# A change to a kernel

A Trainium2 kernel in raw Bass. Each change is traced through the code before it is run; then its result is given, and at the end why.

## The inputs

From the reference program:

~~~python
kernel_name = 'mk_conv_seq_d2_conv_nchw512_5059f5'
~~~

The reference program's inputs, by name, type and shape:

~~~text
x: float32 [8, 512, 128, 128]
L0_conv_w_down: float32 [256, 2, 3, 3]
L0_conv_w_conv: float32 [8, 2]
L0_conv_w_up: float32 [512]
L1_conv_bias: float32 [512]
L1_conv_up_filter: float32 [12]
L1_conv_down_filter: float32 [12]
~~~

## The kernel

This version passes the check below. Parts that the changes do not touch are left out, as marked.

~~~python
from contextlib import ExitStack
import numpy as np
import concourse.bass as bass
from concourse import mybir
ALU = mybir.AluOpType
ACT = mybir.ActivationFunctionType
AX = mybir.AxisListType
F32 = mybir.dt.float32
P = 128
B, CH, H, W = 8, 512, 128, 128
C = CH // 2
CB = C // P
HO, WO = H // 2, W // 2
PX = HO * WO
TAPS = 2 * 3 * 3
K, N = 8, 2
KM_ITERS, EM_ITERS = 10, 10
EPS = 1e-6
FT = 12
UH, UW = 2 * H, 2 * W
SLOPE, GAIN = 0.2, 2.0 ** 0.5
QR = 16
NQ = HO // QR
IN_ROWS = 2 * QR + 1
V_ROWS = 9
T_ROWS = QR - V_ROWS
GR = P // B
G_PX = PX // GR
HALF = P // 2
T = 32
NT = P // T
UP_REACH = [(max(0, 2 * T * r - 5), min(UH, 2 * T * (r + 1) + 5)) for r in range(NT)]
DN_REACH = ((0, 67), (61, 128))
UNITS = B * CH // 2
LOWS = 4
def constants():
# ... lines 37 to 53 left out
    parts["lin"] = np.concatenate([lin, np.zeros((P - HO, H), np.float32)])
    assert (i0[1:-1] == np.repeat(np.arange(HO - 1), 2)).all() and f[0] == f[-1] == 0 and i0[-1] == HO - 1
    parts["lin_rest"] = np.broadcast_to(f[1:-1], (P, 2 * (WO - 1)))
    t = np.arange(FT)[None, :, None]
# ... lines 58 to 67 left out
def build(nc, x, w_down, w_conv, w_up, bias, up_filter, down_filter, consts, out):
    at = constants()[1]
    ctx = ExitStack()
    with ctx:
        def sb(name, shape, dt=F32):
            return ctx.enter_context(nc.sbuf_tensor(name, shape, dt))
        def sem(name):
            return ctx.enter_context(nc.semaphore(name))
        conv_dram = nc.dram_tensor("conv_dram", (B * C, PX), F32, kind="Internal").ap()
        mean_dram = nc.dram_tensor("mean_dram", (B, K, PX), F32, kind="Internal").ap()
        bank = [ctx.enter_context(nc.psum_tensor(f"bank{i}", [P, 512], F32)) for i in range(8)]
# ... lines 79 to 89 left out
        def const(name):
            a, b = at[name]
            return cst[:, a:b]
# ... lines 93 to 97 left out
        def convolution():
            with ExitStack() as own:
                def sb(name, shape, dt=F32):
                    return own.enter_context(nc.sbuf_tensor(name, shape, dt))
                def sem(name):
                    return own.enter_context(nc.semaphore(name))
# ... lines 104 to 115 left out
                UB = CB * NQ
                order = [(i, kh, kw) for i in range(2) for kh in (1, 0, 2) for kw in (1, 0, 2)]
                def conv_in(n, i, kh, kw, r0, r1):
                    c0 = (1, 0, 1)[kw]
                    return rows_in[n % 2][:, i, 2 * r0 + kh:2 * (r1 - 1) + kh + 1:2, c0:c0 + 2 * (63 if kw == 0 else 64) - 1:2]
                block = own.enter_context(nc.Block())
                @block.sync
                def _(sp):
                    sp.dma_start(cst[:], consts[:, 0:n_small]).then_inc(small_loaded, 16)
                    with nc.allow_non_contiguous_dma(reason="a few small weights"):
                        sp.dma_start(tap_w[:], w_down.rearrange("(b c) i h w -> c b (i h w)", b=CB)).then_inc(small_loaded, 16)
                    sp.dma_start(up_f[:], up_filter.rearrange("(o t) -> o t", o=1).to_broadcast([P, FT])).then_inc(small_loaded, 16)
                    sp.dma_start(down_f[:], down_filter.rearrange("(o t) -> o t", o=1).to_broadcast([P, FT])).then_inc(small_loaded, 16)
                    sp.dma_start(w_up_all[:], w_up.rearrange("(o t) -> o t", o=1).to_broadcast([P, CH])).then_inc(small_loaded, 16)
                    sp.dma_start(wc_all[:].rearrange("p k n -> p (k n)"), w_conv.rearrange("k n -> (k n)").rearrange("(o t) -> o t", o=1).to_broadcast([P, K * N])).then_inc(small_loaded, 16)
                    for b in range(B):
                        sp.dma_start(bias_all[:, b * CH:(b + 1) * CH], bias.rearrange("(o t) -> o t", o=1).to_broadcast([P, CH])).then_inc(small_loaded, 16)
                    sp.dma_start(taps[:], consts[:, n_small:n_small + 2 * FT * UH]).then_inc(taps_loaded, 16)
                    def load(b, n, wait):
                        cb, q = n // NQ, n % NQ
                        if wait is not None:
                            sp.wait_ge(v_done, wait)
                            sp.wait_ge(t_done, wait)
                        lo = 1 if q == 0 else 0
                        src = x[bass.ds(b, 1)] if not isinstance(b, int) else x[b:b + 1]
                        src = src.rearrange("o (b c i) h w -> (o b) c i h w", b=CB, i=2)[cb]
                        sp.dma_start(rows_in[n % 2][:, :, lo:, :],
                                     src[:, :, 2 * QR * q - 1 + lo:2 * QR * (q + 1), :]).then_inc(in_loaded[n % 2], 16)
                    for n in range(UB):
                        load(0, n, n - 1 if n >= 2 else None)
                    with sp.Fori(1, B) as b:
                        for n in range(UB):
                            load(b, n, UB * b + n - 1)
                @block.vector
                def _(v):
                    v.memset(ones[:], 1.0).then_inc(ready, 1)
                    v.wait_ge(small_loaded, 16 * (6 + B))
                    v.tensor_tensor(diag[:], ident[:, None, :].to_broadcast([P, CB * TAPS, P]),
                                    tap_w[:].rearrange("p b t -> p (b t)")[:, :, None].to_broadcast([P, CB * TAPS, P]),
                                    ALU.mult).then_inc(diag_ready, 1)
                    v.wait_ge(taps_loaded, 16)
                    v.tensor_scalar(up_f[:], up_f[:], 2.0, None, ALU.mult).then_inc(ready, 1)
                    v.wait_ge(ready, 2)
                    n = 2
                    for t in range(FT):
                        for mat, f, k in ((up_t[:], up_f, 0), (down_t[:].rearrange("p j o -> p (j o)"), down_f, 1)):
                            where = taps[:, (k * FT + t) * UH:(k * FT + t + 1) * UH]
                            if t == 0:
                                v.tensor_scalar(mat, where, f[:, t:t + 1], None, ALU.mult).then_inc(ready, 1)
                            else:
                                v.wait_ge(ready, n - 1)
                                v.scalar_tensor_tensor(out=mat, in0=where, scalar=f[:, t:t + 1], in1=mat,
                                                       op0=ALU.mult, op1=ALU.add).then_inc(ready, 1)
                            n += 1
                    def unit(b, n, first):
                        cb, q = n // NQ, n % NQ
                        v.wait_ge(in_loaded[n % 2], 16 * (n // 2 + 1) if first else (16 * (UB // 2)) * b + 16 * (n // 2 + 1))
                        if not (first and n < 2):
                            v.wait_ge(conv_stored[n % 2], 16 * (n // 2) if first else (16 * (UB // 2)) * b + 16 * (n // 2))
                        for s, (i, kh, kw) in enumerate(order):
                            r0 = 1 if (q == 0 and kh == 0) else 0
                            dst = conv[n % 2][:, r0:V_ROWS, (1 if kw == 0 else 0):]
                            w = tap_w[:, cb, (i * 3 + kh) * 3 + kw:(i * 3 + kh) * 3 + kw + 1]
                            src = conv_in(n, i, kh, kw, r0, V_ROWS)
                            last = s == TAPS - 1
                            if s == 0:
                                ins = v.tensor_scalar(dst, src, w, None, ALU.mult)
                            else:
                                v.wait_ge(vec_step, (TAPS - 1) * n + s if first else (TAPS - 1) * UB * b + ((TAPS - 1) * n + s))
                                ins = v.scalar_tensor_tensor(out=dst, in0=src, scalar=w, in1=dst, op0=ALU.mult, op1=ALU.add)
                            ins.then_inc(v_done if last else vec_step, 1)
                    for n in range(UB):
                        unit(0, n, True)
                    with v.Fori(1, B) as b:
                        for n in range(UB):
                            unit(b, n, False)
                @block.tensor
                def _(pe):
                    pe.wait_ge(diag_ready, 1)
                    def unit(b, n, first):
                        cb = n // NQ
                        pe.wait_ge(in_loaded[n % 2], 16 * (n // 2 + 1) if first else (16 * (UB // 2)) * b + 16 * (n // 2 + 1))
                        if not (first and n < 2):
                            pe.wait_ge(t_copied, n - 1 if first else UB * b + (n - 1))
                        acc = bank[n % 2][:, 0:T_ROWS * WO].rearrange("p (r w) -> p r w", r=T_ROWS)
                        for s, (i, kh, kw) in enumerate(order):
                            mm = pe.matmul(acc[:, :, (1 if kw == 0 else 0):],
                                           diag[:, cb * TAPS + (i * 3 + kh) * 3 + kw, :],
                                           conv_in(n, i, kh, kw, V_ROWS, QR), start=(s == 0), stop=(s == TAPS - 1),
                                           skip_group_check=True)
                        mm.then_inc(t_done, 1)
                    for n in range(UB):
                        unit(0, n, True)
                    with pe.Fori(1, B) as b:
                        for n in range(UB):
                            unit(b, n, False)
                @block.scalar
                def _(act):
                    def unit(b, n, first):
                        cb, q = n // NQ, n % NQ
                        act.wait_ge(t_done, n + 1 if first else UB * b + (n + 1))
                        if not (first and n < 2):
                            act.wait_ge(conv_stored[n % 2], 16 * (n // 2) if first else (16 * (UB // 2)) * b + 16 * (n // 2))
                        nc.scalar.activation(conv[n % 2][:, V_ROWS:, :].rearrange("p r w -> p (r w)"),
                                             bank[n % 2][:, 0:T_ROWS * WO], ACT.Copy).then_inc(t_copied, 1)
                        act.wait_ge(t_copied, n + 1 if first else UB * b + (n + 1))
                        act.wait_ge(v_done, n + 1 if first else UB * b + (n + 1))
                        rows = conv_dram[cb * P:(cb + 1) * P] if first else conv_dram[bass.ds(C * b + cb * P, P)]
                        act.dma_start(rows[:, q * QR * WO:(q + 1) * QR * WO],
                                      conv[n % 2][:].rearrange("p r w -> p (r w)")).then_inc(conv_stored[n % 2], 16)
                    for n in range(UB):
                        unit(0, n, True)
                    with act.Fori(1, B) as b:
                        for n in range(UB):
                            unit(b, n, False)
                    for i in range(2):
                        act.wait_ge(conv_stored[i], 16 * B * UB // 2)
        def clusters(soh, sohn):
            with ExitStack() as own:
                def sb(name, shape, dt=F32):
                    return own.enter_context(nc.sbuf_tensor(name, shape, dt))
                def sem(name):
                    return own.enter_context(nc.semaphore(name))
                NB = PX // P
# ... lines 240 to 270 left out
                step = sem("step")
# ... lines 272 to 290 left out
                ITERS = KM_ITERS + 1
                STEPS = 11
                block = own.enter_context(nc.Block())
                @block.sync
                def _(sp):
                    for cb in range(CB):
                        sp.dma_start(xx[:, cb, :], conv_dram[cb * P:(cb + 1) * P]).then_inc(xx_loaded, 16)
# ... lines 298 to 300 left out
                    def chain(ins):
                        nonlocal n
                        n += 1
                        ins.then_inc(step, 1)
                        v.wait_ge(step, n)
# ... lines 306 to 329 left out
                        def chain_r(ins):
                            nonlocal m
                            m += 1
                            ins.then_inc(step, 1)
                            v.wait_ge(step, r * STEPS + (base + m))
# ... lines 335 to 376 left out
                    chain(v.tensor_tensor(same[:], same[:], const("before").rearrange("p (k j) -> p k j", k=K), ALU.mult))
# ... lines 378 to 435 left out
                def _(act):
                    for t in range(NB * CB // 4):
                        cb, b0 = t % CB, 4 * (t // CB)
                        act.wait_ge(tr_ready, t + 1)
                        nc.scalar.activation(xs_t[:, b0:b0 + 4, cb * P:(cb + 1) * P],
                                             bank[4 + t % 4][:].rearrange("p (t c) -> p t c", t=4), ACT.Copy).then_inc(tr_copied, 1)
                    for t in range(8):
                        act.wait_ge(cl_mm, t + 1)
                        nc.scalar.activation(cl[:, t * 512:(t + 1) * 512], bank[t % 2][0:K, :], ACT.Copy).then_inc(cl_copied, 1)
                    act.wait_ge(cl_mean, 1)
                    nc.scalar.activation(xs[0:K, 0, :], cl[:], ACT.Square, bias=cl_neg[:, 0:1],
                                         accum_out=spread[:, 0:1]).then_inc(cl_spread, 1)
        def cluster_means(sohn):
            with ExitStack() as own:
                def sb(name, shape, dt=F32):
                    return own.enter_context(nc.sbuf_tensor(name, shape, dt))
                def sem(name):
                    return own.enter_context(nc.semaphore(name))
# ... lines 454 to 459 left out
                T = PX // 512
                block = own.enter_context(nc.Block())
                @block.sync
                def _(sp):
                    for b in range(B):
                        if b >= 2:
                            sp.wait_ge(cm_mm, T * (b - 1))
                        sp.dma_start(xb[b % 2][:], conv_dram[b * C:(b + 1) * C].rearrange("(j c) p -> c j p", j=CB)).then_inc(xb_loaded[b % 2], 16)
                @block.tensor
                def _(pe):
                    for b in range(B):
                        pe.wait_ge(xb_loaded[b % 2], 16 * (b // 2 + 1))
                        for t in range(T):
                            u = b * T + t
                            if u >= 4:
                                pe.wait_ge(cm_copied, u - 3)
                            for j in range(CB):
                                mm = pe.matmul(bank[u % 4][0:K, :], sohn[:, j, :], xb[b % 2][:, j, t * 512:(t + 1) * 512],
                                               start=(j == 0), stop=(j == CB - 1))
                            mm.then_inc(cm_mm, 1)
                @block.scalar
                def _(act):
                    for b in range(B):
                        if b >= 2:
                            act.wait_ge(cm_stored[b % 2], 16 * (b // 2))
                        for t in range(T):
                            u = b * T + t
                            act.wait_ge(cm_mm, u + 1)
                            nc.scalar.activation(cm[b % 2][:, t * 512:(t + 1) * 512], bank[u % 4][0:K, :], ACT.Copy).then_inc(cm_copied, 1)
                        act.wait_ge(cm_copied, T * (b + 1))
                        act.dma_start(mean_dram[b], cm[b % 2][:]).then_inc(cm_stored[b % 2], 16)
                    for i in range(2):
                        act.wait_ge(cm_stored[i], 16 * B // 2)
        def mixture(soh):
            with ExitStack() as own:
                def sb(name, shape, dt=F32):
                    return own.enter_context(nc.sbuf_tensor(name, shape, dt))
                def sem(name):
                    return own.enter_context(nc.semaphore(name))
                NK = N * K
# ... lines 500 to 548 left out
                def _(sp):
                    for b in range(B):
                        sp.dma_start(data[b * GR:(b + 1) * GR], mean_dram[b].rearrange("k (g p) -> g k p", g=GR)).then_inc(data_loaded, 16)
                @block.vector
                def _(v):
                    n = 0
                    def chain(ins, wait=True):
                        nonlocal n
                        n += 1
                        ins.then_inc(step, 1)
                        if wait:
                            v.wait_ge(step, n)
# ... lines 561 to 576 left out
                    PER = 1 + (NK - N) + 3 + N + 4 + 8
                    with v.Fori(0, EM_ITERS) as r:
                        m = 0
                        def chain_r(ins, wait=True):
                            nonlocal m
                            m += 1
                            ins.then_inc(step, 1)
                            if wait:
                                v.wait_ge(step, r * PER + (base + m))
# ... lines 586 to 609 left out
                        for i in range(N):
                            for src, o in ((data, 0), (data2, NK)):
                                for k in range(K):
                                    v.tensor_tensor_reduce(out=scrap[:, k + K * (i if o == 0 else 1 - i), :],
                                                           in0=src[:, k, :], in1=resp[:, i, :], scale=1.0, scalar=0.0,
                                                           op0=ALU.mult, op1=ALU.add, accum_out=sums[:, o + i * K + k:o + i * K + k + 1]).then_inc(partial, 1)
                                v.wait_ge(partial, r * (4 * K + 1) + (2 * i + (o > 0) + 1) * K)
# ... lines 617 to 655 left out
                def _(pe):
                    pe.wait_ge(data_loaded, 16 * B)
                    pe.matmul(bank[0][:, 0:K], const("first_of_batch"), data[:, :, 0], start=True, stop=True)
                    pe.matmul(bank[0][:, K:NK], const("last_of_batch"), data[:, :, G_PX - 1], start=True, stop=True)
                    pe.wait_ge(moments, 1)
                    pe.matmul(bank[1][:, 0:K], const("same_batch"), sums[:, 0:K], start=True, stop=True).then_inc(moments_mm, 1)
                    pe.wait_ge(moments, 2)
                    pe.matmul(bank[2][:, 0:K], const("same_batch"), sums[:, K:2 * K], start=True, stop=True).then_inc(moments_mm, 1)
                    with pe.Fori(0, EM_ITERS) as r:
                        pe.wait_ge(partial, r * (4 * K + 1) + (4 * K + 1))
                        pe.matmul(bank[3][:, 0:2 * NK + N], const("same_batch"), sums[:], start=True, stop=True).then_inc(total, 1)
                    pe.wait_ge(y_ready, 1)
                    pe.transpose(bank[4][0:K, 0:P], y[:], ident)
                    for j in range(CB):
                        mm = pe.transpose(bank[5][0:K, j * P:(j + 1) * P], soh[:, j, :], ident)
                    mm.then_inc(yt_mm, 1)
                    pe.wait_ge(yb_ready, 1)
                    for b in range(B):
                        if b >= 2:
                            pe.wait_ge(gate_used, b - 1)
                        pe.matmul(bank[b % 2][:, 0:C], y_b[:, b, :], soh_t[:], start=True, stop=True).then_inc(gate_mm, 1)
                @block.scalar
                def _(act):
                    with act.Fori(0, EM_ITERS) as r:
                        act.wait_ge(params, r + 1)
                        nc.scalar.activation(lvar[:], var[:], ACT.Ln).then_inc(logs, 1)
                        nc.scalar.activation(lwts[:], wts[:], ACT.Ln).then_inc(logs, 1)
                        for k in range(K):
                            for i in range(N):
                                nc.scalar.activation(sq[:, i * K + k, :], data[:, k, :], ACT.Square,
                                                     bias=mu_neg[:, i * K + k:i * K + k + 1]).then_inc(squared, 1)
                        act.wait_ge(shifted, r + 1)
                        nc.scalar.activation(resp[:], maha[:], ACT.Exp).then_inc(expd, 1)
                    act.wait_ge(z_ready, 1)
                    nc.scalar.activation(y[:], z[:], ACT.Exp, scale=-1.0).then_inc(e_ready, 1)
        def resample():
            with ExitStack() as own:
                def sb(name, shape, dt=F32):
                    return own.enter_context(nc.sbuf_tensor(name, shape, dt))
                def sem(name):
                    return own.enter_context(nc.semaphore(name))
                img = [sb(f"img{i}", [P, 2, 2, W]) for i in range(2)]
                low = sb("low", [P, LOWS, WO])
                low_v = sb("low_v", [P, LOWS, WO])
                low_d = sb("low_d", [P, LOWS, WO - 1])
                low_f = sb("low_f", [P, LOWS, WO - 1, 2])
                lift = [sb(f"lift{i}", [P, LOWS, W]) for i in range(2)]
                x_sum = [sb(f"x_sum{i}", [P, 2, 2, W]) for i in range(2)]
                up1 = [sb(f"up1_{i}", [P, 2, 2, UH]) for i in range(2)]
                slope_t = [[sb(f"slope_t{e}_{i}", [P, 2 * UW]) for i in range(2)] for e in range(2)]
                leaky = [sb(f"leaky{i}", [P, 2, 2, 2, UW]) for i in range(2)]
                dn1 = [sb(f"dn1_{i}", [P, 2, 2, 2, H]) for i in range(2)]
                res = [sb(f"res{i}", [P, 4, W]) for i in range(2)]
                img_loaded = [sem(f"img_loaded{i}") for i in range(2)]
                low_loaded = sem("low_loaded")
                res_stored = [sem(f"res_stored{i}") for i in range(2)]
                biased = sem("biased")
                b1_mm = sem("b1_mm")
                b1_out = sem("b1_out")
                lift_step = sem("lift_step")
                lifted = sem("lifted")
                x_summed = sem("x_summed")
                padded = sem("padded")
                up_step = sem("up_step")
                u1_out0 = sem("u1_out0")
                u1_out1 = sem("u1_out1")
                slope_out = sem("slope_out")
                leaky_out = sem("leaky_out")
                d1_mm = sem("d1_mm")
                d1_out = sem("d1_out")
                d2_mm = sem("d2_mm")
                res_ready = sem("res_ready")
                u1_acc = bank[0:2]
                u2_acc = (bank[2:4], bank[4:6])
                d1_acc = bank[6:8]
                d2_acc = bank[1]
                b1_acc = bank[7][:, 0:LOWS * WO]
                images = x.rearrange("b c h w -> h (b c) w")
                results = out.rearrange("b c h w -> h (b c) w")
                lows = conv_dram.rearrange("c (h w) -> h c w", h=HO)
                ITEMS = ((1, 0), (2, 0, 0), (2, 1, 1), (2, 0, 1), (2, 1, 0), (1, 1))
                STEPS = 2 * len(ITEMS)
                PAIRS = UNITS // 2
                FIRST, LAST = -2, PAIRS + 2
                STEP = 4
                PE_STEP = 2
                LOOP0, LOOP1 = STEP, PAIRS - STEP
                def schedule(eng, slot, step=STEP):
                    for u in range(FIRST, LOOP0):
                        slot(u, 0, u)
                    with eng.Fori(LOOP0 // step, LOOP1 // step) as r:
                        for m in range(step):
                            slot(None, r, m)
                    for u in range(LOOP1, LAST + 1):
                        slot(u, 0, u)
                def has(u, lag):
                    return u is None or 0 <= u - lag < PAIRS
                def after(u, n):
                    return u is None or u >= n
                def cnt(u, r, m, k, per=1, of=1, step=STEP):
                    if u is not None:
                        return (u + k) // of * per
                    return r * (step // of * per) + (m + k) // of * per
                block = own.enter_context(nc.Block())
                @block.sync
                def _(sp):
                    def load_low(u, r, m):
                        g = cnt(u, r, m, 4, per=2)
                        done = cnt(u, r, m, 4, of=2)
                        if u is None:
                            g, done = sp.snap(g), sp.snap(done)
                        if after(u, -2):
                            sp.wait_ge(b1_mm, done)
                        sp.dma_start(low[0:HO], lows[:, bass.ds(g, LOWS), :] if u is None else lows[:, g:g + LOWS, :]).then_inc(low_loaded, 16)
                    def load_img(u, r, m):
                        p = m % 2
                        g = cnt(u, r, m, 2, per=4)
                        used = cnt(u, r, m, 1)
                        if u is None:
                            g, used = sp.snap(g), sp.snap(used)
                        if after(u, 0):
                            sp.wait_ge(x_summed, used)
                        sp.dma_start(img[p][:].rearrange("p e i w -> p (e i) w"),
                                     images[:, bass.ds(g, 4), :] if u is None else images[:, g:g + 4, :]).then_inc(img_loaded[p], 16)
                    def store(u, r, m):
                        p = (m - 3) % 2
                        g = (u - 3) * 4 if u is not None else sp.snap(r * (4 * STEP) + (m - 3) * 4)
                        sp.wait_ge(res_ready, cnt(u, r, m, -2))
                        sp.dma_start(results[:, bass.ds(g, 4), :] if u is None else results[:, g:g + 4, :], res[p][:]).then_inc(res_stored[p], 16)
                    def slot(u, r, m):
                        if has(u, -2):
                            load_img(u, r, m)
                        if m % 2 == 0 and has(u, -4):
                            load_low(u, r, m)
                        if has(u, 3):
                            store(u, r, m)
                    slot(-4, 0, -4)
                    schedule(sp, slot)
                    for i in range(2):
                        sp.wait_ge(res_stored[i], 16 * PAIRS // 2)
                @block.gpsimd
                def _(pool):
                    pool.wait_ge(small_loaded, 16)
                    weights = const("lin_rest").rearrange("p (w t) -> p w t", t=2)[:, None].to_broadcast([P, LOWS, WO - 1, 2])
                    def add_bias(u, r, m):
                        p = (m + 1) % 2
                        pool.wait_ge(img_loaded[p], cnt(u, r, m, 1 + 2, per=16, of=2))
                        g = cnt(u, r, m, 1, per=4)
                        bg = bias_all[:, bass.ds(g, 4)] if u is None else bias_all[:, g:g + 4]
                        pix = img[p][:].rearrange("p e i w -> p (e i) w")
                        nc.gpsimd.tensor_tensor(pix, pix, bg[:, :, None].to_broadcast([P, 4, W]), ALU.add).then_inc(biased, 1)
                    def widen(u, r, m):
                        dst = lift[(m // 2 + 1) % 2]
                        if after(u, 2):
                            pool.wait_ge(x_summed, cnt(u, r, m, 0))
                        pool.wait_ge(b1_out, cnt(u, r, m, 4, of=2))
                        nc.gpsimd.tensor_tensor(low_d[:], low_v[:, :, 1:WO], low_v[:, :, 0:WO - 1], ALU.subtract).then_inc(lift_step, 1)
                        nc.gpsimd.tensor_copy(dst[:, :, 0:W:W - 1], low_v[:, :, 0:WO:WO - 1]).then_inc(lift_step, 1)
                        pool.wait_ge(lift_step, cnt(u, r, m, 2, per=3, of=2) + 1)
                        nc.gpsimd.tensor_tensor(low_f[:], low_d[:, :, :, None].to_broadcast([P, LOWS, WO - 1, 2]), weights,
                                                ALU.mult).then_inc(lift_step, 1)
                        pool.wait_ge(lift_step, cnt(u, r, m, 2, per=3, of=2) + 3)
                        nc.gpsimd.tensor_tensor(dst[:, :, 1:W - 1].rearrange("p c (w t) -> p c w t", t=2), low_f[:],
                                                low_v[:, :, 0:WO - 1, None].to_broadcast([P, LOWS, WO - 1, 2]), ALU.add).then_inc(lifted, 1)
                    def slot(u, r, m):
                        if has(u, -1):
                            add_bias(u, r, m)
                        if m % 2 == 0 and has(u, -2):
                            widen(u, r, m)
                    schedule(pool, slot)
                @block.tensor
                def _(pe):
                    pe.wait_ge(ready, 2 + 2 * FT)
                    pe.wait_ge(padded, 1)
                    def down(acc, src, j, first):
                        a, b = DN_REACH[j]
                        return pe.matmul(acc[:, a:b], src, down_t[:, j, a:b], start=first, stop=False, skip_group_check=True)
                    def cols(c):
                        return slice(HALF * c, HALF * (c + 1))
                    def rise(acc, src, rt, first):
                        a, b = UP_REACH[rt]
                        for c in range(2):
                            mm = pe.matmul(acc[cols(c), a:b], src[:, cols(c)], up_t[T * rt:T * (rt + 1), a:b],
                                           start=first, stop=False, skip_group_check=True)
                        return mm
                    def first_down(e, p):
                        for j in range(2):
                            for i in range(2):
                                for k in range(2):
                                    for c in range(2):
                                        mm = down(d1_acc[e][cols(c), (2 * j + i) * H:(2 * j + i + 1) * H],
                                                  leaky[p][:, e, i, k, cols(2 * j + c)], k, j == i == k == 0)
                        mm.then_inc(d1_mm, 1)
                    def slot(u, r, m):
                        group = m % 2 == 0 and has(u, -2)
                        p = m % 2
                        used = set()
                        for t in range(STEPS if has(u, 0) or has(u, 1) else 0):
                            if t >= 2:
                                pe.wait_ge(up_step, cnt(u, r, m, 0, per=STEPS, step=PE_STEP) + (t - 1))
                            for rt in range(NT):
                                at = (t - 3 * rt) % STEPS
                                item, half = ITEMS[at // 2], at % 2
                                rows = slice(T * rt, T * (rt + 1))
                                if item[0] == 1 and has(u, 0):
                                    i = item[1]
                                    if not used & {(1, 0), (1, 1)}:
                                        pe.wait_ge(x_summed, cnt(u, r, m, 1, step=PE_STEP))
                                    if item not in used and i == 0 and after(u, 1):
                                        pe.wait_ge(u1_out0, cnt(u, r, m, 0, step=PE_STEP))
                                    if item not in used and i == 1 and after(u, 1):
                                        pe.wait_ge(u1_out1, cnt(u, r, m, 0, step=PE_STEP))
                                        if after(u, 4):
                                            pe.wait_ge(res_ready, cnt(u, r, m, -3, step=PE_STEP))
                                    mm = rise(u1_acc[i][:, half * UH:(half + 1) * UH], x_sum[p][rows, half, i, :], rt, item not in used)
                                    used.add(item)
                                if item[0] == 2 and has(u, 1):
                                    e, i = item[1:]
                                    if item not in used:
                                        if i == 0:
                                            pe.wait_ge(u1_out0, cnt(u, r, m, 0, step=PE_STEP))
                                        else:
                                            pe.wait_ge(u1_out1, cnt(u, r, m, 0, step=PE_STEP))
                                        if after(u, 2):
                                            pe.wait_ge(leaky_out, cnt(u, r, m, -2, per=4, step=PE_STEP) + (2 * e + i + 1))
                                    mm = rise(u2_acc[e][i][:, half * UW:(half + 1) * UW], up1[1 - p][rows, i, e, half * P:(half + 1) * P],
                                              rt, item not in used)
                                    used.add(item)
                            mm.then_inc(up_step, 1)
                        if group:
                            pe.wait_ge(low_loaded, cnt(u, r, m, 2 + 2, per=16, of=2, step=PE_STEP))
                            if after(u, 3):
                                pe.wait_ge(d1_out, cnt(u, r, m, -2, per=2, step=PE_STEP))
                            for c in range(2):
                                mm = pe.matmul(b1_acc[cols(c)], const("lin")[:, cols(c)], low[:].rearrange("p c w -> p (c w)"),
                                               start=True, stop=True)
                            mm.then_inc(b1_mm, 1)
                        if has(u, 2):
                            pe.wait_ge(leaky_out, cnt(u, r, m, -1, per=4, step=PE_STEP))
                            if after(u, 3):
                                pe.wait_ge(d1_out, cnt(u, r, m, -3, per=2, step=PE_STEP) + 1)
                            first_down(0, p)
                        if has(u, 3):
                            pe.wait_ge(d1_out, cnt(u, r, m, -2, per=2, step=PE_STEP))
                            if has(u, 0):
                                pe.wait_ge(u1_out1, cnt(u, r, m, 1, step=PE_STEP))
                            elif after(u, 4):
                                pe.wait_ge(res_ready, cnt(u, r, m, -3, step=PE_STEP))
                            for e in range(2):
                                for i in range(2):
                                    for j in range(2):
                                        for c in range(2):
                                            mm = down(d2_acc[cols(c), (2 * e + i) * W:(2 * e + i + 1) * W],
                                                      dn1[1 - p][:, e, j, i, cols(c)], j, e == i == j == 0)
                            mm.then_inc(d2_mm, 1)
                        if has(u, 2):
                            if after(u, 3):
                                pe.wait_ge(d1_out, cnt(u, r, m, -2, per=2, step=PE_STEP))
                            if group:
                                pe.wait_ge(b1_out, cnt(u, r, m, 4, of=2, step=PE_STEP))
                            first_down(1, p)
                    schedule(pe, slot, PE_STEP)
                @block.scalar
                def _(act):
                    def slope(u, r, m, e):
                        for i in range(2):
                            if after(u, 2):
                                act.wait_ge(leaky_out, cnt(u, r, m, -2, per=4) + (2 * e + i + 1))
                            nc.scalar.activation(slope_t[e][i][:], u2_acc[e][i][:], ACT.Copy, scale=SLOPE * GAIN).then_inc(slope_out, 1)
                    def slot(u, r, m):
                        p = m % 2
                        if has(u, 1):
                            act.wait_ge(up_step, cnt(u, r, m, 1, per=STEPS))
                            slope(u, r, m, 0)
                        if m % 2 == 0 and has(u, -2):
                            act.wait_ge(b1_mm, cnt(u, r, m, 4, of=2))
                            if after(u, 0):
                                act.wait_ge(lifted, cnt(u, r, m, 2, of=2))
                            nc.scalar.activation(low_v[:].rearrange("p c w -> p (c w)"), b1_acc, ACT.Copy).then_inc(b1_out, 1)
                        if has(u, 1):
                            slope(u, r, m, 1)
                        if has(u, 0):
                            act.wait_ge(up_step, cnt(u, r, m, 1, per=STEPS))
                            nc.scalar.activation(up1[p][:, 0].rearrange("p e h -> p (e h)"), u1_acc[0][:], ACT.Copy).then_inc(u1_out0, 1)
                        if has(u, 3):
                            act.wait_ge(d2_mm, cnt(u, r, m, -2))
                            if after(u, 5):
                                act.wait_ge(res_stored[1 - p], cnt(u, r, m, -3, per=16, of=2))
                            nc.scalar.activation(res[1 - p][:].rearrange("p i w -> p (i w)"), d2_acc[:], ACT.Copy).then_inc(res_ready, 1)
                        if has(u, 2):
                            for e in range(2):
                                act.wait_ge(d1_mm, cnt(u, r, m, -2, per=2) + (e + 1))
                                if e == 0 and after(u, 4):
                                    act.wait_ge(d2_mm, cnt(u, r, m, -3))
                                nc.scalar.activation(dn1[p][:, e].rearrange("p j i h -> p (j i h)"), d1_acc[e][:], ACT.Copy).then_inc(d1_out, 1)
                    schedule(act, slot)
                @block.vector
                def _(v):
                    v.memset(low[HO:P], 0.0).then_inc(padded, 1)
                    def slot(u, r, m):
                        if has(u, 0):
                            v.wait_ge(up_step, cnt(u, r, m, 1, per=STEPS))
                            v.tensor_copy(up1[m % 2][:, 1].rearrange("p e h -> p (e h)"), u1_acc[1][:]).then_inc(u1_out1, 1)
                        if has(u, 1):
                            if after(u, 3):
                                v.wait_ge(d1_mm, cnt(u, r, m, -2, per=2))
                            for e in range(2):
                                for i in range(2):
                                    v.wait_ge(slope_out, cnt(u, r, m, -1, per=4) + (2 * e + i + 1))
                                    v.scalar_tensor_tensor(out=leaky[1 - m % 2][:, e, i].rearrange("p k w -> p (k w)"), in0=u2_acc[e][i][:],
                                                           scalar=GAIN, in1=slope_t[e][i][:], op0=ALU.mult, op1=ALU.max).then_inc(leaky_out, 1)
                        if has(u, -1):
                            n = (m + 1) % STEP
                            v.wait_ge(lifted, cnt(u, r, m, 1 + 2, of=2))
                            v.wait_ge(biased, cnt(u, r, m, 2))
                            for e in range(2):
                                for i in range(2):
                                    c0 = cnt(u, r, m, 1, per=4) + (2 * e + i)
                                    cf = coef[:, bass.ds(c0, 1)] if u is None else coef[:, c0:c0 + 1]
                                    ins = v.scalar_tensor_tensor(out=x_sum[n % 2][:, e, i, :], in0=lift[n // 2][:, 2 * (n % 2) + e, :],
                                                                 scalar=cf, in1=img[n % 2][:, e, i, :], op0=ALU.mult, op1=ALU.add)
                            ins.then_inc(x_summed, 1)
                    schedule(v, slot)
        soh = sb("soh", [P, CB, K])
        sohn = sb("sohn", [P, CB, K])
        convolution()
        clusters(soh, sohn)
        cluster_means(sohn)
        mixture(soh)
        resample()
_NAMES = ["x", "L0_conv_w_down", "L0_conv_w_conv", "L0_conv_w_up", "L1_conv_bias", "L1_conv_up_filter", "L1_conv_down_filter"]
def kernel(**inputs):
    import concourse.bacc as _bacc
    from concourse.bass_utils import run_bass_kernel_spmd as _run
    nc = _bacc.Bacc("TRN2", target_bir_lowering=False, num_devices=1)
    arrays, args = {}, []
    for name in _NAMES:
        a = np.ascontiguousarray(inputs[name])
        arrays[f"in_{name}"] = a
        args.append(nc.dram_tensor(f"in_{name}", a.shape, mybir.dt.from_np(a.dtype), kind="ExternalInput").ap())
    a = constants()[0]
    arrays["in_consts"] = a
    args.append(nc.dram_tensor("in_consts", a.shape, F32, kind="ExternalInput").ap())
    out = nc.dram_tensor("out_0", (B, CH, H, W), F32, kind="ExternalOutput").ap()
    build(nc, *args, out)
    r = _run(nc, [arrays], core_ids=[0])
    return r.results[0]["out_0"]
~~~

## The check

Each version is built for the chip and then run in the instruction-level simulator with its race detector on. The run must end, and the outputs must be finite and agree with the reference within bounds. A version can fail by a data race, a semaphore race, a deadlock, NaN or inf, wrong values, a read of memory that it has not written, or a refusal by the build. The simulator fills memory that was never written with NaN and refuses most reads of bytes that still belong to an earlier tile. The race detector takes semaphore waits and drains, with what follows from them, as order. Queue order serves between TensorE's matmuls and transposes, except in the row-tile case below; on another engine it does not order a compute instruction's write after an earlier compute instruction's read, whatever the distance. It also counts as data races, when nothing orders them, two engines on one PSUM bank and 32-partition quadrant, reads included; two matmuls from different row tiles of one tiling mode into one bank and quadrant; and two Pool instructions in which different Q7 cores both read or both write the same 16 partitions, the cores being counted from each operand's start partition. A wait on an engine's compute instruction covers its earlier compute instructions. Most reads of SBUF or PSUM bytes last written under another tensor's name are refused, padding included.

## Change 1, to the kernel above

~~~diff
--- before.py
+++ after.py
@@ -736,10 +736,10 @@
                 ITEMS = ((1, 0), (2, 0, 0), (2, 1, 1), (2, 0, 1), (2, 1, 0), (1, 1))
                 STEPS = 2 * len(ITEMS)
                 PAIRS = UNITS // 2
-                FIRST, LAST = -2, PAIRS + 2
+                FIRST, LAST = -4, PAIRS + 2
                 STEP = 4
                 PE_STEP = 2
-                LOOP0, LOOP1 = STEP, PAIRS - STEP
+                LOOP0, LOOP1 = STEP, PAIRS - 2 * STEP
                 def schedule(eng, slot, step=STEP):
                     for u in range(FIRST, LOOP0):
                         slot(u, 0, u)
@@ -760,20 +760,20 @@
                 @block.sync
                 def _(sp):
                     def load_low(u, r, m):
-                        g = cnt(u, r, m, 4, per=2)
-                        done = cnt(u, r, m, 4, of=2)
+                        g = cnt(u, r, m, 6, per=2)
+                        done = cnt(u, r, m, 6, of=2)
                         if u is None:
                             g, done = sp.snap(g), sp.snap(done)
-                        if after(u, -2):
+                        if after(u, -4):
                             sp.wait_ge(b1_mm, done)
                         sp.dma_start(low[0:HO], lows[:, bass.ds(g, LOWS), :] if u is None else lows[:, g:g + LOWS, :]).then_inc(low_loaded, 16)
                     def load_img(u, r, m):
-                        p = m % 2
-                        g = cnt(u, r, m, 2, per=4)
-                        used = cnt(u, r, m, 1)
+                        p = (m + 1) % 2
+                        g = cnt(u, r, m, 3, per=4)
+                        used = cnt(u, r, m, 2)
                         if u is None:
                             g, used = sp.snap(g), sp.snap(used)
-                        if after(u, 0):
+                        if after(u, -1):
                             sp.wait_ge(x_summed, used)
                         sp.dma_start(img[p][:].rearrange("p e i w -> p (e i) w"),
                                      images[:, bass.ds(g, 4), :] if u is None else images[:, g:g + 4, :]).then_inc(img_loaded[p], 16)
@@ -783,13 +783,14 @@
                         sp.wait_ge(res_ready, cnt(u, r, m, -2))
                         sp.dma_start(results[:, bass.ds(g, 4), :] if u is None else results[:, g:g + 4, :], res[p][:]).then_inc(res_stored[p], 16)
                     def slot(u, r, m):
-                        if has(u, -2):
+                        if has(u, -3):
                             load_img(u, r, m)
-                        if m % 2 == 0 and has(u, -4):
+                        if m % 2 == 0 and has(u, -6):
                             load_low(u, r, m)
                         if has(u, 3):
                             store(u, r, m)
-                    slot(-4, 0, -4)
+                    for u in range(-6, FIRST):
+                        slot(u, 0, u)
                     schedule(sp, slot)
                     for i in range(2):
                         sp.wait_ge(res_stored[i], 16 * PAIRS // 2)
@@ -798,29 +799,29 @@
                     pool.wait_ge(small_loaded, 16)
                     weights = const("lin_rest").rearrange("p (w t) -> p w t", t=2)[:, None].to_broadcast([P, LOWS, WO - 1, 2])
                     def add_bias(u, r, m):
-                        p = (m + 1) % 2
-                        pool.wait_ge(img_loaded[p], cnt(u, r, m, 1 + 2, per=16, of=2))
-                        g = cnt(u, r, m, 1, per=4)
+                        p = m % 2
+                        pool.wait_ge(img_loaded[p], cnt(u, r, m, 2 + 2, per=16, of=2))
+                        g = cnt(u, r, m, 2, per=4)
                         bg = bias_all[:, bass.ds(g, 4)] if u is None else bias_all[:, g:g + 4]
                         pix = img[p][:].rearrange("p e i w -> p (e i) w")
                         nc.gpsimd.tensor_tensor(pix, pix, bg[:, :, None].to_broadcast([P, 4, W]), ALU.add).then_inc(biased, 1)
                     def widen(u, r, m):
-                        dst = lift[(m // 2 + 1) % 2]
-                        if after(u, 2):
-                            pool.wait_ge(x_summed, cnt(u, r, m, 0))
-                        pool.wait_ge(b1_out, cnt(u, r, m, 4, of=2))
+                        dst = lift[(m // 2) % 2]
+                        if after(u, 0):
+                            pool.wait_ge(x_summed, cnt(u, r, m, 2))
+                        pool.wait_ge(b1_out, cnt(u, r, m, 6, of=2))
                         nc.gpsimd.tensor_tensor(low_d[:], low_v[:, :, 1:WO], low_v[:, :, 0:WO - 1], ALU.subtract).then_inc(lift_step, 1)
                         nc.gpsimd.tensor_copy(dst[:, :, 0:W:W - 1], low_v[:, :, 0:WO:WO - 1]).then_inc(lift_step, 1)
-                        pool.wait_ge(lift_step, cnt(u, r, m, 2, per=3, of=2) + 1)
+                        pool.wait_ge(lift_step, cnt(u, r, m, 4, per=3, of=2) + 1)
                         nc.gpsimd.tensor_tensor(low_f[:], low_d[:, :, :, None].to_broadcast([P, LOWS, WO - 1, 2]), weights,
                                                 ALU.mult).then_inc(lift_step, 1)
-                        pool.wait_ge(lift_step, cnt(u, r, m, 2, per=3, of=2) + 3)
+                        pool.wait_ge(lift_step, cnt(u, r, m, 4, per=3, of=2) + 3)
                         nc.gpsimd.tensor_tensor(dst[:, :, 1:W - 1].rearrange("p c (w t) -> p c w t", t=2), low_f[:],
                                                 low_v[:, :, 0:WO - 1, None].to_broadcast([P, LOWS, WO - 1, 2]), ALU.add).then_inc(lifted, 1)
                     def slot(u, r, m):
-                        if has(u, -1):
+                        if has(u, -2):
                             add_bias(u, r, m)
-                        if m % 2 == 0 and has(u, -2):
+                        if m % 2 == 0 and has(u, -4):
                             widen(u, r, m)
                     schedule(pool, slot)
                 @block.tensor
@@ -847,7 +848,7 @@
                                                   leaky[p][:, e, i, k, cols(2 * j + c)], k, j == i == k == 0)
                         mm.then_inc(d1_mm, 1)
                     def slot(u, r, m):
-                        group = m % 2 == 0 and has(u, -2)
+                        group = m % 2 == 0 and has(u, -4)
                         p = m % 2
                         used = set()
                         for t in range(STEPS if has(u, 0) or has(u, 1) else 0):
@@ -883,7 +884,9 @@
                                     used.add(item)
                             mm.then_inc(up_step, 1)
                         if group:
-                            pe.wait_ge(low_loaded, cnt(u, r, m, 2 + 2, per=16, of=2, step=PE_STEP))
+                            pe.wait_ge(low_loaded, cnt(u, r, m, 4 + 2, per=16, of=2, step=PE_STEP))
+                            if u is not None and -2 <= u < 4:
+                                pe.wait_ge(b1_out, cnt(u, r, m, 4, of=2, step=PE_STEP))
                             if after(u, 3):
                                 pe.wait_ge(d1_out, cnt(u, r, m, -2, per=2, step=PE_STEP))
                             for c in range(2):
@@ -912,31 +915,32 @@
                             if after(u, 3):
                                 pe.wait_ge(d1_out, cnt(u, r, m, -2, per=2, step=PE_STEP))
                             if group:
-                                pe.wait_ge(b1_out, cnt(u, r, m, 4, of=2, step=PE_STEP))
+                                pe.wait_ge(b1_out, cnt(u, r, m, 6, of=2, step=PE_STEP))
                             first_down(1, p)
                     schedule(pe, slot, PE_STEP)
                 @block.scalar
                 def _(act):
-                    def slope(u, r, m, e):
-                        for i in range(2):
-                            if after(u, 2):
-                                act.wait_ge(leaky_out, cnt(u, r, m, -2, per=4) + (2 * e + i + 1))
-                            nc.scalar.activation(slope_t[e][i][:], u2_acc[e][i][:], ACT.Copy, scale=SLOPE * GAIN).then_inc(slope_out, 1)
+                    def slope(u, r, m, e, i):
+                        if after(u, 2):
+                            act.wait_ge(leaky_out, cnt(u, r, m, -2, per=4) + (2 * e + i + 1))
+                        nc.scalar.activation(slope_t[e][i][:], u2_acc[e][i][:], ACT.Copy, scale=SLOPE * GAIN).then_inc(slope_out, 1)
                     def slot(u, r, m):
                         p = m % 2
                         if has(u, 1):
                             act.wait_ge(up_step, cnt(u, r, m, 1, per=STEPS))
-                            slope(u, r, m, 0)
-                        if m % 2 == 0 and has(u, -2):
-                            act.wait_ge(b1_mm, cnt(u, r, m, 4, of=2))
-                            if after(u, 0):
-                                act.wait_ge(lifted, cnt(u, r, m, 2, of=2))
-                            nc.scalar.activation(low_v[:].rearrange("p c w -> p (c w)"), b1_acc, ACT.Copy).then_inc(b1_out, 1)
-                        if has(u, 1):
-                            slope(u, r, m, 1)
+                            slope(u, r, m, 0, 0)
+                            slope(u, r, m, 0, 1)
+                            slope(u, r, m, 1, 0)
                         if has(u, 0):
                             act.wait_ge(up_step, cnt(u, r, m, 1, per=STEPS))
                             nc.scalar.activation(up1[p][:, 0].rearrange("p e h -> p (e h)"), u1_acc[0][:], ACT.Copy).then_inc(u1_out0, 1)
+                        if has(u, 1):
+                            slope(u, r, m, 1, 1)
+                        if m % 2 == 0 and has(u, -4):
+                            act.wait_ge(b1_mm, cnt(u, r, m, 6, of=2))
+                            if after(u, -2):
+                                act.wait_ge(lifted, cnt(u, r, m, 4, of=2))
+                            nc.scalar.activation(low_v[:].rearrange("p c w -> p (c w)"), b1_acc, ACT.Copy).then_inc(b1_out, 1)
                         if has(u, 3):
                             act.wait_ge(d2_mm, cnt(u, r, m, -2))
                             if after(u, 5):
@@ -964,13 +968,13 @@
                                     v.wait_ge(slope_out, cnt(u, r, m, -1, per=4) + (2 * e + i + 1))
                                     v.scalar_tensor_tensor(out=leaky[1 - m % 2][:, e, i].rearrange("p k w -> p (k w)"), in0=u2_acc[e][i][:],
                                                            scalar=GAIN, in1=slope_t[e][i][:], op0=ALU.mult, op1=ALU.max).then_inc(leaky_out, 1)
-                        if has(u, -1):
-                            n = (m + 1) % STEP
-                            v.wait_ge(lifted, cnt(u, r, m, 1 + 2, of=2))
-                            v.wait_ge(biased, cnt(u, r, m, 2))
+                        if has(u, -2):
+                            n = (m + 2) % STEP
+                            v.wait_ge(lifted, cnt(u, r, m, 2 + 2, of=2))
+                            v.wait_ge(biased, cnt(u, r, m, 3))
                             for e in range(2):
                                 for i in range(2):
-                                    c0 = cnt(u, r, m, 1, per=4) + (2 * e + i)
+                                    c0 = cnt(u, r, m, 2, per=4) + (2 * e + i)
                                     cf = coef[:, bass.ds(c0, 1)] if u is None else coef[:, c0:c0 + 1]
                                     ins = v.scalar_tensor_tensor(out=x_sum[n % 2][:, e, i, :], in0=lift[n // 2][:, 2 * (n % 2) + e, :],
                                                                  scalar=cf, in1=img[n % 2][:, e, i, :], op0=ALU.mult, op1=ALU.add)
~~~

### Trace

1. The hunks, in order.
 - Constants: FIRST goes from -2 to -4, and LOOP1 from PAIRS-4 to PAIRS-8.
 - sync: `load_low` runs 6 pairs ahead and `load_img` 3 ahead, with new waits on b1_mm and x_summed. The prologue now starts at slot -6.
 - gpsimd: `add_bias` works on pair u+2, `widen` on the group of pair u+4. This touches img, lift, low_v and lift_step.
 - tensor: the lift matmul into bank 7 (`b1_acc`) is for pair u+4, with an extra b1_out wait for slots -2..3 and a changed wait before `first_down(1, p)`.
 - scalar: the slopes are split, the up1 copy comes before slope(1,1), and the low_v copy comes after it.
 - vector: x_sum is made for pair u+2.

2. Bounds and loop counts. UNITS = 8*512/2 = 2048, so PAIRS = 1024, LOOP0 = 4, LOOP1 = 1016. `Fori(1, 254)` by 4 covers u = 4..1015, and PE's `Fori(2, 508)` by 2 covers the same. Inside the loop `has` is always true. The farthest need is `has(u, -6)` at u = 1014, pair 1020, so the loop never oversteps. In the tail the last `load_low` is u = 1016, g = 2044, rows 2044..2047 of 2048. The last `load_img` is u = 1020, g = 4092, inside 4096. The highest coef index is 4*1023+3 = 4095. All are in bounds.

3. The low buffer. Slot u loads group (u+6)/2. u=-6 loads group 0 with no wait. u=-4 loads group 1 after `sp.wait_ge(b1_mm, done)` with done = 1. PE slot -4 waits low_loaded for (-4+6)//2*16 = 16, runs group 0, and makes b1_mm 1. In a loop trip, u=8, sync waits b1_mm 7; PE slot 8 runs group 6, the seventh. So the one buffer is reused only after its reader ends, and no two low loads are in flight together. Rows 64..127 come from the vector memset, which `pe.wait_ge(padded, 1)` covers.

4. The img buffer. Slot u loads pair u+3 into img[(u+1)%2], the right parity. The prior owner is pair u+1, and the wait is x_summed >= u+2, which means pairs 0..u+1 are summed. u=-1: pair 2 into img[0], wait 1, pair 0 done. u=-3 and -2 need none. Pool slot u waits img_loaded[u%2] >= 16*((u+4)//2): u=-2 gives 16, u=0 gives 32, which is loads of pairs 0 and 2. Loop form at u=6 (r=1, m=2): 32+48 = 80, pairs 0,2,4,6,8, five loads. This agrees.

5. Could the vector now overwrite x_sum while PE still reads it? Slot u writes pair u+2 into x_sum[u%2], the very buffer PE's rises of slot u read. The vector's slot starts with `v.wait_ge(up_step, cnt(u, r, m, 1, per=STEPS))`, that is 12(u+1), the last up_step of PE slot u. All `rise` calls of the slot precede that increment, and a wait on it covers the earlier matmuls. For u=-2 and -1 there is no wait, but the buffers have no earlier reader. The last writer is u = 1021, where `has(u, 0)` still holds. Pair u's reads are therefore complete before each overwrite.

6. The lift buffer. Widen at slot u makes group G = (u+4)/2 in lift[(m//2)%2]. m=-4 gives lift[0], m=-2 gives lift[1], m=0 gives lift[0]. The vector takes n=(m+2)%4 and lift[n//2]: u=-2 lift[0], u=0 lift[1] for pair 2, group 1. Matches. The overwritten group G-2 is pairs u and u+1, and x_summed >= u+2 covers both. u=0 waits 2; u=-2 writes a fresh buffer. The vector's lifted wait (u+4)//2 is group (u+2)//2 plus one, and biased u+3 covers pair u+2.

7. low_v, low_d, low_f. Act at u rewrites low_v after lifted >= (u+4)/2, all groups before G. u=-2 waits 1 through `if after(u, -2)`; u=-4 needs none. lift_step base is 3G: `cnt(u, r, m, 4, per=3, of=2)` gives 0 at u=-4 and 3 at u=-2. In a loop, u=6: 6+9 = 15, and G=5. Is low_f written in the next widen while the previous add reads it? Pool waits b1_out (u+6)/2, and act raised that only after the previous lifted, so the add has completed. low_d's reader is covered by the +3 wait.

8. Bank 7, shared by `b1_acc` and d1_acc[1], is the riskiest place.
 - Slot -4: first use.
 - Slots -2, 0, 2: the new wait is b1_out >= 1, 2, 3, so the previous group has been copied out.
 - Slot 2: before `first_down(1, p)`, b1_out >= (2+6)//2 = 4, group 3 copied.
 - Slot 3: d1_out >= 2 before bank 7 is rewritten.
 - Slot 4, in the loop: no direct b1_out wait before the group matmul. Slot 2's wait already covered group 3. The bank then held slot 3's down result, and d1_out >= cnt(-2, per=2) = 4 means both copies of act slots 2 and 3 are done.
 - Slot 4 `first_down(1)`: b1_out >= 5, group 4.
 - Last group, u = 1018: `has(u, 2)` holds, so the wait before `first_down(1)` is 512, exactly the number of groups.
 Each writer finds the bank read out. Group matmuls use start=True, and no d1 accumulation is open across one: `first_down(1)` of one slot ends before the next slot's group.

9. Scalar reorder. Slopes keep the order 00, 01, 10, 11, so the vector's slope_out counts still name the same tiles. Each keeps its leaky_out wait, so slope_t is not overwritten early. The up1[p] copy still follows up_step 12(u+1), and PE slot u-1's reads of that buffer are covered by it. PE's u1_out0 count is unchanged. For u=0 only the up1 copy runs, followed by the b1 copy.

10. Does the reorder close a cycle? Steady slot u:
 - PE's steps need x_summed u+1 (vector slot u-2), the u1_out counts and leaky_out of slot u-1.
 - PE's group needs the low load of sync slot u-2 and d1_out of act slot u-1.
 - PE's d2 part needs u1_out1 u+1, the vector's first act of slot u, after up_step.
 - `first_down(1)` needs act's b1 copy of slot u. That needs slopes (leaky_out from vector slot u-1), b1_mm already issued, and lifted from pool slot u-2.
 - Pool slot u-2 needs x_summed u (vector slot u-3) and act's b1 copy of slot u-2.
 - Act's d2_mm and d1_mm waits come after the b1 copy.
 - Vector slot u needs biased u+3 from pool slot u, whose image was issued at sync slot u-1 after x_summed u+1, vector slot u-2.
 - Sync slot u waits x_summed u+2 (vector slot u-1), b1_mm of PE slot u, then res_ready of act slot u.
 Every edge goes to an earlier slot or an earlier part of this one.

11. Prologue by hand. Sync -6 loads low 0; PE -4 runs group 0; act -4 copies; pool -4 lifts group 0. Sync -4 loads low 1 and -3 loads img 0. PE -2 takes b1_out 1, runs group 1. Pool -2 adds bias to pair 0. Vector -2 waits lifted 1, biased 1, and raises x_summed to 1. Sync -1 then loads pair 2. PE 0 waits x_summed 1 and runs. Nothing stalls. The Trainium skill says full increments of 16 per DMA mean that all data landed, and these waits use whole totals.

12. Lines of convolution, constants and mixture, some of them left out, feed coef, bias_all and cst, which the change does not alter; separate blocks precede this one. No new tensor, shape or engine operand is introduced, so legality and space are as before.

13. Weighing. No fault was found. The riskiest new accesses are x_sum for pair u+2, closed by the vector's up_step wait of 12(u+1), and the early bank 7 matmul, closed by the b1_out waits in slots -2..2 and then by d1_out. The forecast is that the check passes.

Verdict before the run: it passes the check (chance of passing: 91 in 100).

### Result

The version passed the check. It also gave the right result on a Trainium2 chip.

## Why change 1 passed

A near version failed with a data race:

~~~text
PsumBankConflict: PSUM bank conflict (core 0): PE WRITE(bank7) and the earlier Activation READ(bank7) both use PSUM bank 7, partitions 0-31, and nothing orders them: the earlier instruction is Activation instruction #417 and engine PE is only synchronized with Activation instructions through #416.
Prior Instruction I-5660 : ACT Activation wait:S[b1_mm]>=1 out=[dt.float32@low_v_set:[[256, 128], [1, 256]]] in=[dt.float32@bank7_set:[[512, 128], [1, 256]], 0, 1, 0] func=ActivationFunctionType.Copy  update:S[b1_out]++1
[cut]
~~~

From that version to this one:

~~~diff
--- before.py
+++ after.py
@@ -886,4 +886,6 @@
                         if group:
                             pe.wait_ge(low_loaded, cnt(u, r, m, 4 + 2, per=16, of=2, step=PE_STEP))
+                            if u is not None and -2 <= u < 4:
+                                pe.wait_ge(b1_out, cnt(u, r, m, 4, of=2, step=PE_STEP))
                             if after(u, 3):
                                 pe.wait_ge(d1_out, cnt(u, r, m, -2, per=2, step=PE_STEP))
~~~

The place most easily broken is bank 7, shared by `b1_acc` and `d1_acc[1]`. The group matmul now starts at slot -4, while the first `first_down(1, p)` with its b1_out wait comes only at slot 2. In slots -2 and 0 only the added line orders the new matmul after ScalarE's copy of the previous group: `pe.wait_ge(b1_out, cnt(u, r, m, 4, of=2, step=PE_STEP))` gives 1 and 2. In slot 2 it gives 3, but there the `u1_out0` wait of 2 before the rises already covers the copy of group 2, since ScalarE makes that copy in slot 0, before its `up1` copy of slot 1. `low_loaded` does not help, since sync's load of group 1 waits only on b1_mm.

The near version lacks exactly that line. Its message names the Activation read of bank 7 that waits `S[b1_mm]>=1`, which is the copy of group 0, and a PE write that is synchronized only with the instruction before it. The writer's id is cut; it is likely the group 1 matmul of slot -2.

From slot 4 on, slot 2's b1_out wait of 4 and d1_out >= 4 close the bank, and each later group repeats the pattern. The rule is in the message, and the Trainium skill states it for the chip as well: two engines on one PSUM bank and quadrant need a semaphore between them.

The trace in hindsight. The forecast was right. Step 8 decided it: it gives b1_out 1, 2 and 3 at slots -2, 0 and 2, then 4 at slot 2, d1_out 4 and b1_out 5 at slot 4, and 512 for the last group at u = 1018. All of these recount correctly. Steps 5, 6 and 7 close the x_sum, lift and low_v reuse, and step 10's edges recount to earlier slots or earlier parts. The pass settles the deadlock doubt of steps 10 and 11 for this program. Step 12 rests partly on left-out lines for coef, bias_all and cst, which the change leaves alone.

To carry over. When a software-pipelined stage is moved to earlier slots and shares a PSUM bank with another stage, check the prologue slots where the other stage does not yet run: its waits, which order the bank in steady state, are missing there.
